# A change to a kernel

A Trainium2 kernel in Tile. Each change is traced through the code before it is run; then its result is given, and at the end why.

## The inputs

From the reference program:

~~~python
kernel_name = 'mk_xattn_seq_d1_seqx_r2_da25b8'
~~~

The reference program's inputs, by name, type and shape:

~~~text
x: float32 [4, 2048, 512]
ctx_1024: float32 [4, 77, 512]
mask_BxSxS2_bk1: bool [4, 2048, 77]
L0_xattn_wq: float32 [512, 512]
L0_xattn_wk: float32 [512, 512]
L0_xattn_wv: float32 [512, 512]
L0_xattn_wo: float32 [512, 512]
L0_xattn_gamma: float32 [512]
L0_xattn_beta: float32 [512]
~~~

## The kernel

This version passes the check below.

~~~python
import contextlib
from contextlib import ExitStack
import concourse.bass as bass
import concourse.tile as tile
from concourse import mybir
from concourse._compat import with_exitstack
F32 = mybir.dt.float32
F32R = mybir.dt.float32r
BF16 = mybir.dt.bfloat16
U8 = mybir.dt.uint8
AF = mybir.ActivationFunctionType
ALU = mybir.AluOpType
AX = mybir.AxisListType
PSUM = bass.MemoryType.PSUM
P = 128
D = 512
H = 16
HD = 32
NK = 77
TAIL_K = 19
NK2 = NK + TAIL_K
NP = H // 2
PW = 160
GH = 4
NG = H // GH
HEADS = [GH * g + j for j in range(GH) for g in range(NG)]
NC_D = D // P
BLK = 256
MASKED = -3.0e38
EPS = 1.0e-5
WARM = 10
NPB = 3
TAILV = 8
LONE = 4
KSCALE = 1.0 / HD**0.5
@with_exitstack
def xattn_layernorm(
    ctx: ExitStack,
    tc: tile.TileContext,
    x: bass.AP,
    xT: bass.AP,
    ctxT: bass.AP,
    mask: bass.AP,
    wq: bass.AP,
    wk: bass.AP,
    wv: bass.AP,
    wo: bass.AP,
    gamma: bass.AP,
    beta: bass.AP,
    out: bass.AP,
):
    nc = tc.nc
    NB = mask.shape[0]
    TPB = mask.shape[2]
    NT = NB * TPB
    NBLK = NT // 2
    ctx.enter_context(tc.manual_schedule())
    const = ctx.enter_context(tc.tile_pool(name="const", bufs=1))
    sb = ctx.enter_context(tc.tile_pool(name="sb", bufs=2))
    ps = ctx.enter_context(tc.tile_pool(name="ps", bufs=8, space=PSUM))
    def bank(name):
        return ps.tile([P, 512], F32, tag="mm", name=name)
    const.tile([P, 96], F32, name="pad")
    wqh = const.tile([P, NC_D, D], F32R, name="wqh")
    wql = const.tile([P, NC_D, D], F32R, name="wql")
    woh = const.tile([P, NC_D, D], F32R, name="woh")
    wol = const.tile([P, NC_D, D], F32R, name="wol")
    kct = const.tile([P, NG, NB, NK2], F32, name="kct")
    vsb = const.tile([NK2, NB, D], F32, name="vsb")
    gam = const.tile([P, D], F32, name="gam")
    bet = const.tile([P, D], F32, name="bet")
    small = const.tile([P, 128], F32, name="small")
    mhalf, mneg, gates = small[:, 0:2], small[:, 2:4], small[:, 4:5]
    pbuf = [const.tile([P, NP, PW], F32, name=f"pbuf{i}") for i in range(NPB)]
    vm = small[:NK2, 64:128].rearrange("p (a r) -> p a r", a=2)
    stage_a = sb.tile([P, 2, NC_D, D], F32, tag="PT", name="stage_a")
    stage_b = sb.tile([P, 2, NC_D, D], F32, tag="PT", name="stage_b")
    ctx_f = sb.tile([P, NC_D, NB, NK2], F32, tag="B", name="ctx_f")
    ctx_h = sb.tile([P, NC_D, NB, NK2], F32R, tag="B", name="ctx_h")
    wvh = [sb.tile([P, D], F32R, tag="o", bufs=6, name=f"wvh{c}") for c in range(NC_D)]
    wv2 = [sb.tile([P, 2, D], F32R, tag=t, name=f"wvl{t}") for t in ("AH", "AL")]
    wvl = [wv2[c // 2][:, c % 2] for c in range(NC_D)]
    ctx_2 = [sb.tile([P, 2, NB, NK2], F32R, tag=t, name=f"ctx_l{t}") for t in ("AH", "AL")]
    ctx_s = [[ctx_h[:, c], ctx_2[c // 2][:, c % 2]] for c in range(NC_D)]
    def wview(w, c):
        return w[c * P : (c + 1) * P, :]
    def split(hi, lo, src):
        nc.scalar.copy(hi, src)
        nc.vector.tensor_tensor(lo, src, hi.bitcast(F32), ALU.subtract)
    def keys_of(h):
        return slice(TAIL_K, NK2) if h % 2 == 0 else slice(0, NK)
    blk, qd, qp, bat, pts = {}, {}, {}, {}, {}
    scs, nmax, sums, bts, at, pas = {}, {}, {}, {}, {}, {}
    xr, od, pos, mvs, rns, vd, ris, oe = {}, {}, {}, {}, {}, {}, {}, {}
    def load_xT(b):
        f = sb.tile([P, NC_D, BLK], F32, tag="xtf", name=f"xtf_{b}")
        nc.sync.dma_start(f, xT[b])
        blk[b] = [None, f]
    def cast_xT(b):
        h = sb.tile([P, NC_D, BLK], F32R, tag="xth", bufs=3, name=f"xth_{b}")
        nc.scalar.copy(h, blk[b][1])
        blk[b][0] = h
    def split_xT(b):
        h, f = blk[b]
        l = sb.tile([P, NC_D, BLK], F32R, tag="xtl", name=f"xtl_{b}")
        eng = nc.vector if b == 1 else nc.gpsimd
        eng.tensor_tensor(l, f, h.bitcast(F32), ALU.subtract)
        blk[b] = [h, l]
    def q_half(b, half):
        h, l = blk[b]
        if half == 0:
            qd[b] = sb.tile([P, NG, BLK], F32, tag="q", name=f"q_{b}")
        pq = bank(f"pq_{b}_{half}")
        for i in range(2):
            m = 2 * half + i
            ms = slice(m * P, (m + 1) * P)
            n = 0
            for c in range(NC_D):
                for w, r in ((wqh, h), (wqh, l), (wql, h)):
                    nc.tensor.matmul(
                        pq[:, i * BLK : (i + 1) * BLK], w[:, c, ms], r[:, c, :], start=(n == 0), stop=(n == 11)
                    )
                    n += 1
        qp[b, half] = pq
    def q_evac(b, half):
        pv = qp.pop((b, half)).rearrange("p (m r) -> p m r", m=2)
        nc.vector.tensor_copy(qd[b][:, 2 * half : 2 * half + 2, :], pv)
    def keys_part(pks, m, cs):
        for c in cs:
            n = 0
            for w, i in ((woh, 0), (woh, 1), (wol, 0)):
                nc.tensor.matmul(
                    pks[m][:, : NB * (NK + 1)],
                    w[:, c, m * P : (m + 1) * P],
                    ctx_s[c][i][:, :, : NK + 1],
                    start=(c == 0 and n == 0),
                    stop=(c == NC_D - 1 and n == 2),
                )
                n += 1
    def keys_evac(pks, m):
        for i, eng in ((m, nc.scalar), (m + 1, nc.vector)):
            pk = pks[i][:, : NB * (NK + 1)].rearrange("p (b k) -> p b k", b=NB)[:, :, :NK]
            for dst, src in ((kct[:, i, :, TAIL_K:], pk), (kct[:, i, :, :TAIL_K], pk[:, :, NK - TAIL_K :])):
                if eng is nc.scalar:
                    eng.activation(dst, src, AF.Copy, scale=KSCALE)
                else:
                    eng.tensor_scalar(dst, src, KSCALE, None, ALU.mult)
    def value_rows():
        vi = sb.tile([NK2, 2, 32], F32, tag="o", bufs=6, name="vi")
        for q0 in range(0, NK2, 32):
            for a, (z0, z1) in enumerate(((NK, NK2), (NK - TAIL_K, NK))):
                nc.vector.memset(vi[q0 : q0 + 32, a], 1.0)
                lo, hi = max(z0, q0), min(z1, q0 + 32)
                if lo < hi:
                    nc.vector.memset(vi[q0 : q0 + 32, a, lo - q0 : hi - q0], 0.0)
        nc.vector.transpose(vm, vi)
    def values(b):
        pv = bank(f"pv_{b}")
        n = 0
        for c in range(NC_D):
            for i, v in ((0, wvh), (0, wvl), (1, wvh)):
                nc.tensor.matmul(pv[:NK2, :], ctx_s[c][i][:, b, :], v[c], start=(n == 0), stop=(n == 11))
                n += 1
        vd[b] = pv
    def values_evac(b):
        pv = vd.pop(b)[:NK2].rearrange("p (q a d) -> p q a d", a=2, d=HD)
        for a in range(2):
            nc.vector.tensor_scalar(
                vsb[:, b].rearrange("p (q a d) -> p q a d", a=2, d=HD)[:, :, a], pv[:, :, a], vm[:, a, 0:1], None, ALU.mult
            )
    def load_wv():
        for c in range(NC_D):
            nc.sync.dma_start(stage_b[:, 0, c], wview(wv, c))
            nc.gpsimd.dma_start(wvh[c], wview(wv, c))
    def gate(src):
        nc.gpsimd.tensor_copy(gates, src)
    def split_wv():
        for c in range(NC_D):
            nc.vector.tensor_tensor(wvl[c], stage_b[:, 0, c], wvh[c].bitcast(F32), ALU.subtract)
    def load_wo():
        for c in range(NC_D):
            nc.sync.dma_start(stage_b[:, 1, c], wview(wo, c))
        nc.gpsimd.dma_start(woh, wo.rearrange("(c p) e -> p c e", p=P))
        nc.sync.dma_start(gam, gamma.to_broadcast((P, D)))
        nc.sync.dma_start(bet, beta.to_broadcast((P, D)))
    def split_wo(c):
        nc.vector.tensor_tensor(wol[:, c], stage_b[:, 1, c], woh[:, c].bitcast(F32), ALU.subtract)
    def load_mask(b):
        m8 = sb.tile([P, TPB, NK], U8, tag="m8", bufs=1, name=f"m8_{b}")
        nc.sync.dma_start(m8, mask[b])
        mb = sb.tile([P, TPB, NK2], BF16, tag="mb", name=f"mb_{b}")
        nz = sb.tile([P, TPB], F32, tag="nz", name=f"nz_{b}")
        bat[b] = (mb, nz, m8)
    def mask_bias(b, ts=slice(0, TPB)):
        mb, nz, m8 = bat[b]
        nc.vector.tensor_scalar(mb[:, ts, TAIL_K:], m8[:, ts], MASKED, None, ALU.mult)
        nc.vector.tensor_copy(mb[:, ts, :TAIL_K], mb[:, ts, NK:])
    def mask_nan(b):
        mb, nz, m8 = bat[b]
        nc.vector.tensor_reduce(nz, m8, AX.X, ALU.min)
        nc.vector.tensor_scalar(nz, nz, 3.0e38, 10.0, ALU.mult, ALU.mult)
        nc.vector.tensor_scalar(nz, nz, 0.0, EPS, ALU.mult, ALU.add)
    def scores(t):
        b = t // 2
        qs = qd[b]
        rs = slice((t % 2) * P, (t % 2) * P + P)
        nmax[t] = sb.tile([P, H], F32, tag="nm", bufs=3, name=f"nm_{t}")
        sums[t] = sb.tile([P, H], F32, tag="sum", bufs=3, name=f"sum_{t}")
        sc = scs[t] = [bank(f"sc_{t}_{j}") for j in range(GH)]
        for g in range(NG):
            for j in range(GH):
                q = slice(HD * j, HD * (j + 1))
                nc.tensor.matmul(
                    sc[j][:, g * NK : (g + 1) * NK],
                    qs[q, g, rs],
                    kct[q, g, t // TPB, keys_of(j)],
                    start=True,
                    stop=True,
                )
    def maxima(t, lo, hi):
        pb = pbuf[t % NPB]
        mb = bat[t // TPB][0]
        nm = nmax[t]
        for h in HEADS[lo:hi]:
            g, j = divmod(h, GH)
            nc.vector.tensor_tensor_reduce(
                pb[:, h // 2, (h % 2) * NK : (h % 2 + 1) * NK],
                scs[t][j][:, g * NK : (g + 1) * NK],
                mb[:, t % TPB, keys_of(h)],
                -1.0,
                3.0e38,
                ALU.add,
                ALU.min,
                accum_out=nm[:, h : h + 1],
            )
    def exps(t, lo, hi):
        pb = pbuf[t % NPB]
        for h in HEADS[lo:hi]:
            nc.scalar.activation(
                pb[:, h // 2, (h % 2) * NK : (h % 2 + 1) * NK],
                pb[:, h // 2, (h % 2) * NK : (h % 2 + 1) * NK],
                AF.Exp,
                bias=nmax[t][:, h : h + 1],
                scale=-1.0,
                accum_out=sums[t][:, h : h + 1],
            )
    def recip(t):
        ris[t] = sb.tile([P, H], F32, tag="ri", bufs=3, name=f"ri_{t}")
        nc.vector.reciprocal(ris[t], sums[t])
    def normalise(t):
        pv = pbuf[t % NPB][:, :, : 2 * NK].rearrange("p q (a k) -> p q a k", a=2)
        rv = ris[t].rearrange("p (q a) -> p q a", a=2)[:, :, :, None]
        nc.gpsimd.tensor_tensor(pv, pv, rv.to_broadcast((P, NP, 2, NK)), ALU.mult)
    def half_view(ap, r):
        return ap.rearrange("p (g r a) -> p g r a", r=2, a=2)[:, :, r]
    def recip_half(t, r):
        if r == 0:
            ris[t] = sb.tile([P, H], F32, tag="ri", bufs=3, name=f"ri_{t}")
        nc.vector.reciprocal(half_view(ris[t], r), half_view(sums[t], r))
    def normalise_half(t, r):
        pv = pbuf[t % NPB].rearrange("p (g r) w -> p g r w", r=2)[:, :, r, : 2 * NK]
        pv = pv.rearrange("p g (a k) -> p g a k", a=2)
        rv = half_view(ris[t], r)[:, :, :, None]
        nc.gpsimd.tensor_tensor(pv, pv, rv.to_broadcast((P, NG, 2, NK)), ALU.mult)
    def transp(t):
        b, tt = divmod(t, 2)
        if tt == 0:
            bts[b] = sb.tile([P, 5, NP, 2, 32], F32, tag="B", name=f"B_{b}")
        nc.vector.transpose(
            bts[b][:, :, :, tt, :].rearrange("p c q r -> p q c r"),
            pbuf[t % NPB].rearrange("p q (c r) -> p q c r", c=5),
        )
    def regroup(b, queues=(nc.sync,)):
        pts[b] = sb.tile([P, 4, 2, NP * 2 * 32], F32, tag="PT", name=f"PT_{b}")
        pt = pts[b]
        bt = bts[b].rearrange("p c q t r -> p c (q t r)")
        n = 0
        for c in range(3):
            src = bt[:, 2:3].to_broadcast((P, 2, NP * 2 * 32)) if c == 2 else bt[:, c : c + 4 : 3]
            for i in range(4):
                queues[n % len(queues)].dma_start(pt[32 * c : 32 * c + 32, i], src[32 * i : 32 * i + 32])
                n += 1
    def av(b):
        pt = pts[b].rearrange("p i a (q t r) -> p i a q t r", q=NP, t=2)
        for i in range(2):
            pas[b, i] = bank(f"pa_{b}_{i}")
        for g in range(NG):
            for j in range(GH):
                h = g * GH + j
                nc.tensor.matmul(
                    pas[b, g // 2][HD * j : HD * (j + 1), (g % 2) * BLK : (g % 2 + 1) * BLK],
                    vsb[:, 2 * b // TPB, HD * h : HD * (h + 1)],
                    pt[:NK2, :, h % 2, h // 2].rearrange("p i t r -> p t i r"),
                    start=True,
                    stop=True,
                )
    def av_hi(b, i):
        if i == 0:
            at[b] = [sb.tile([P, NG, BLK], F32R, tag=t, name=f"{t}_{b}") for t in ("AH", "AL")]
        nc.scalar.copy(at[b][0][:, 2 * i : 2 * i + 2], pas[b, i].rearrange("p (m r) -> p m r", m=2))
    def av_lo(b, i):
        hv = at[b][0][:, 2 * i : 2 * i + 2]
        pv = pas[b, i].rearrange("p (m r) -> p m r", m=2)
        nc.vector.tensor_tensor(at[b][1][:, 2 * i : 2 * i + 2], pv, hv.bitcast(F32), ALU.subtract)
    def av_evac(b):
        for i in range(2):
            av_hi(b, i)
            av_lo(b, i)
    def load_x(t):
        xr[t] = sb.tile([P, D], F32, tag="xr", bufs=4, name=f"xr_{t}")
        nc.sync.dma_start(xr[t], x[t * P : (t + 1) * P, :])
    def o_proj(t):
        b, tt = divmod(t, 2)
        rs = slice(tt * P, tt * P + P)
        ah, al = at[b]
        pos[t] = bank(f"po_{t}")
        for c in range(NC_D):
            for n, (a, w) in enumerate(((ah, woh), (ah, wol), (al, woh))):
                nc.tensor.matmul(
                    pos[t],
                    a[:, c, rs],
                    w[:, c, :],
                    start=(c == 0 and n == 0),
                    stop=(c == NC_D - 1 and n == 2),
                )
    def residual(t):
        b, tt = divmod(t, 2)
        if t >= NT - LONE - 2:
            if tt == 0:
                oe[b] = sb.tile([P, 2, D], F32, tag="xtl", name=f"o_{t}") if b < NBLK - 1 else sb.tile(
                    [P, 2, D], F32, tag="xth", bufs=3, name=f"o_{t}"
                )
            o = od[t] = oe[b][:, tt]
        else:
            o = od[t] = sb.tile([P, D], F32, tag="o", bufs=6, name=f"o_{t}")
        nc.vector.tensor_tensor(o, pos.pop(t), xr.pop(t), ALU.add)
    def moments(t):
        b, tt = divmod(t, 2)
        st = sb.tile([P, 6], F32, tag="st", bufs=3, name=f"st_{t}")
        nc.vector.bn_stats(st, od[t])
        if tt == 0:
            mvs[b] = sb.tile([P, 2, 2], F32, tag="mv", bufs=3, name=f"mv_{b}")
            rns[b] = sb.tile([P, 2, 2], F32, tag="rn", bufs=3, name=f"rn_{b}")
        mv, rn = mvs[b], rns[b]
        nc.vector.bn_aggr(mv[:, tt, :], st)
        nz = bat[t // TPB][1]
        lone = t >= NT - LONE
        if lone or tt == 1:
            j = slice(tt, tt + 1) if lone else slice(0, 2)
            k = (t - tt) % TPB
            nc.gpsimd.tensor_tensor(rn[:, 0, j], mv[:, j, 1], nz[:, k + j.start : k + j.stop], ALU.add)
            nc.gpsimd.tensor_tensor(rn[:, 0, j], rn[:, 0, j], mhalf[:, j], ALU.pow)
            if t < NT - TAILV:
                nc.gpsimd.tensor_tensor(rn[:, 1, :], mv[:, :, 0], rn[:, 0, :], ALU.mult)
                nc.gpsimd.tensor_tensor(rn[:, 1, :], rn[:, 1, :], mneg, ALU.mult)
    def stats(t):
        residual(t)
        moments(t)
    def scale(t):
        o = od[t]
        b, tt = divmod(t, 2)
        mv, rn = mvs[b], rns[b]
        if t >= NT - TAILV:
            nc.vector.scalar_tensor_tensor(o, o, mv[:, tt, 0:1], gam, ALU.subtract, ALU.mult)
            nc.vector.scalar_tensor_tensor(o, o, rn[:, 0, tt : tt + 1], bet, ALU.mult, ALU.add)
        else:
            nc.scalar.activation(o, o, AF.Identity, bias=rn[:, 1, tt : tt + 1], scale=rn[:, 0, tt : tt + 1])
    def affine(t):
        o = od[t]
        nc.gpsimd.tensor_tensor(o, o, gam, ALU.mult)
        nc.gpsimd.tensor_tensor(o, o, bet, ALU.add)
    def store(t):
        nc.sync.dma_start(out[t * P : (t + 1) * P, :], od.pop(t))
    nc.gpsimd.memset(mhalf, -0.5)
    nc.gpsimd.memset(mneg, -1.0)
    for pb in pbuf:
        nc.gpsimd.memset(pb[:, :, 2 * NK :], 0.0)
    warm = const.tile([P, D], BF16, name="warm")
    nc.vector.memset(warm, 0.0)
    pw = bank("pw")
    for i in range(WARM):
        nc.tensor.matmul(pw, warm[:, :P], warm, start=True, stop=True)
    x0f = sb.tile([P, NC_D, BLK], F32, tag="xtf", name="xtf_0")
    x0h = sb.tile([P, NC_D, BLK], F32R, tag="xth", bufs=3, name="xth_0")
    x0l = sb.tile([P, NC_D, BLK], F32R, tag="xtl", name="xtl_0")
    blk[0] = [x0h, x0l]
    qd[0] = sb.tile([P, NG, BLK], F32, tag="q", name="q_0")
    for c in range(NC_D):
        nc.sync.dma_start(x0f[:, c], xT[0, :, c])
        nc.sync.dma_start(stage_a[:, 0, c], wview(wq, c))
    for c in range(0, NC_D, 2):
        nc.sync.dma_start(ctx_f[:, c : c + 2], ctxT[:, c : c + 2])
    for c in range(NC_D):
        nc.sync.dma_start(stage_a[:, 1, c], wview(wk, c))
    load_mask(0)
    load_xT(1)
    value_rows()
    pq0 = [bank(f"pq_0_{m}") for m in range(NG)]
    for c in range(NC_D):
        split(x0h[:, c], x0l[:, c], x0f[:, c])
        split(wqh[:, c], wql[:, c], stage_a[:, 0, c])
        for m in range(NG):
            for n, (w, r) in enumerate(((wqh, x0h), (wqh, x0l), (wql, x0h))):
                nc.tensor.matmul(
                    pq0[m][:, :BLK],
                    w[:, c, m * P : (m + 1) * P],
                    r[:, c, :],
                    start=(c == 0 and n == 0),
                    stop=(c == NC_D - 1 and n == 2),
                )
    for c in range(NC_D):
        split(ctx_s[c][0], ctx_s[c][1], ctx_f[:, c])
        split(woh[:, c], wol[:, c], stage_a[:, 1, c])
    for m in range(0, NG, 2):
        nc.scalar.copy(qd[0][:, m], pq0[m][:, :BLK])
        nc.vector.tensor_copy(qd[0][:, m + 1], pq0[m + 1][:, :BLK])
    pks = [bank(f"pk_{m}") for m in range(NG)]
    for m in range(NG):
        keys_part(pks, m, (0, 1))
    for m in range(NG):
        keys_part(pks, m, (2, 3))
    cast_xT(1)
    split_xT(1)
    q_half(1, 0)
    mask_bias(0, slice(0, 1))
    gate(stage_a[:, 1, NC_D - 1, D - 1 :])
    load_wv()
    for m in range(0, NG, 2):
        keys_evac(pks, m)
    load_xT(2)
    for u in range(0, NT - 3, 2):
        n = u // 2
        m, k = divmod(u, TPB)
        if 3 <= n + 3 < NBLK:
            load_xT(n + 3)
        for t in (u - 4, u - 3):
            if t >= 0:
                load_x(t)
        scores(u)
        maxima(u, 0, H // 2)
        q_evac(n + 1, 0)
        maxima(u, H // 2, H)
        if n + 2 < NBLK:
            cast_xT(n + 2)
        exps(u, 0, 3 * H // 4)
        for v in list(vd):
            values_evac(v)
        if n + 2 < NBLK:
            split_xT(n + 2)
        if u == 0:
            mask_bias(0, slice(1, TPB))
            split_wv()
        if u >= 6:
            o_proj(u - 6)
        for v in {2: (1,)}.get(u, ()):
            values(v)
        q_half(n + 1, 1)
        if u >= 6:
            residual(u - 6)
            moments(u - 6)
        if u:
            transp(u - 1)
            regroup(n - 1)
        if u >= 8:
            scale(u - 8)
            scale(u - 7)
        exps(u, 3 * H // 4, H)
        if u >= 8:
            affine(u - 8)
        q_evac(n + 1, 1)
        if u == 0:
            load_wo()
        if u == 2:
            split_wo(0)
            split_wo(1)
        if k == TPB - 6 and m + 1 < NB:
            load_mask(m + 1)
        if k == TPB - 4 and m + 1 < NB:
            mask_bias(m + 1)
        if k == TPB - 2 and m + 1 < NB:
            mask_nan(m + 1)
        if u + 1 == NT - 3:
            break
        scores(u + 1)
        maxima(u + 1, 0, 3 * H // 4)
        recip(u)
        maxima(u + 1, 3 * H // 4, H)
        exps(u + 1, 0, H // 4)
        normalise(u)
        if u >= 8:
            affine(u - 7)
        for v in list(vd):
            values_evac(v)
        if u >= 4:
            av(n - 2)
            av_hi(n - 2, 0)
            av_hi(n - 2, 1)
        exps(u + 1, H // 4, H)
        if u >= 5:
            o_proj(u - 5)
        if u >= 4:
            av_lo(n - 2, 0)
        if u >= 5:
            residual(u - 5)
        if u >= 4:
            av_lo(n - 2, 1)
        transp(u)
        for v in {0: (0,), 2: (2, 3)}.get(u, ()):
            values(v)
        q_half(n + 2, 0)
        if u >= 5:
            moments(u - 5)
        if u == 0:
            mask_nan(0)
        if u == 2:
            split_wo(2)
            split_wo(3)
        recip(u + 1)
        normalise(u + 1)
        if u >= 8:
            store(u - 8)
            store(u - 7)
    A, L = NT - 3, NBLK - 1
    scores(A)
    maxima(A, 0, H)
    recip(A - 1)
    normalise(A - 1)
    affine(A - 8)
    av(L - 3)
    av_hi(L - 3, 0)
    av_hi(L - 3, 1)
    exps(A, 0, H)
    o_proj(A - 6)
    av_lo(L - 3, 0)
    av_lo(L - 3, 1)
    residual(A - 6)
    scores(A + 1)
    maxima(A + 1, 0, H)
    recip(A)
    transp(A - 1)
    normalise(A)
    exps(A + 1, 0, H)
    moments(A - 6)
    store(A - 9)
    store(A - 8)
    o_proj(A - 5)
    transp(A)
    regroup(L - 1, (nc.sync, nc.sync, nc.gpsimd))
    scores(A + 2)
    maxima(A + 2, 0, H)
    av(L - 2)
    av_hi(L - 2, 0)
    av_hi(L - 2, 1)
    recip(A + 1)
    normalise(A + 1)
    av_lo(L - 2, 0)
    av_lo(L - 2, 1)
    residual(A - 5)
    moments(A - 5)
    load_x(A - 3)
    exps(A + 2, 0, H)
    o_proj(A - 4)
    recip_half(A + 2, 0)
    normalise_half(A + 2, 0)
    residual(A - 4)
    transp(A + 1)
    load_x(A - 2)
    recip_half(A + 2, 1)
    normalise_half(A + 2, 1)
    scale(A - 7)
    scale(A - 6)
    o_proj(A - 3)
    av(L - 1)
    av_hi(L - 1, 0)
    av_hi(L - 1, 1)
    transp(A + 2)
    regroup(L, (nc.sync, nc.scalar, nc.gpsimd))
    av_lo(L - 1, 0)
    av_lo(L - 1, 1)
    moments(A - 4)
    affine(A - 7)
    residual(A - 3)
    load_x(A - 1)
    moments(A - 3)
    o_proj(A - 2)
    residual(A - 2)
    load_x(A)
    moments(A - 2)
    affine(A - 6)
    store(A - 7)
    store(A - 6)
    o_proj(A - 1)
    av(L)
    av_evac(L)
    residual(A - 1)
    load_x(A + 1)
    moments(A - 1)
    o_proj(A)
    scale(A - 5)
    store(A - 5)
    residual(A)
    load_x(A + 2)
    moments(A)
    scale(A - 4)
    store(A - 4)
    o_proj(A + 1)
    residual(A + 1)
    moments(A + 1)
    scale(A - 3)
    scale(A - 2)
    store(A - 3)
    store(A - 2)
    scale(A - 1)
    store(A - 1)
    o_proj(A + 2)
    residual(A + 2)
    moments(A + 2)
    for f in (A, A + 1, A + 2):
        scale(f)
        store(f)
def kernel(
    x,
    ctx_1024,
    mask_BxSxS2_bk1,
    L0_xattn_wq,
    L0_xattn_wk,
    L0_xattn_wv,
    L0_xattn_wo,
    L0_xattn_gamma,
    L0_xattn_beta,
):
    import numpy as np
    import concourse.bacc as bacc
    from concourse.bass_utils import run_bass_kernel_spmd
    x = np.asarray(x)
    c = np.asarray(ctx_1024)
    mk = np.asarray(mask_BxSxS2_bk1)
    B, S, Dm = x.shape
    NKc = c.shape[1]
    N = B * S
    xf = np.ascontiguousarray(x.reshape(N, Dm))
    arrays = {
        "x": xf,
        "xT": np.ascontiguousarray(xf.reshape(N // BLK, BLK, Dm // P, P).transpose(0, 3, 2, 1)),
        "ctxT": np.ascontiguousarray(
            np.concatenate([c, c[:, NK - TAIL_K :]], 1).reshape(B, NK2, Dm // P, P).transpose(3, 2, 0, 1)
        ),
        "mask": np.ascontiguousarray(mk.reshape(B, S // P, P, NKc).transpose(0, 2, 1, 3)),
        "wq": np.ascontiguousarray(L0_xattn_wq),
        "wk": np.ascontiguousarray(L0_xattn_wk),
        "wv": np.ascontiguousarray(L0_xattn_wv),
        "wo": np.ascontiguousarray(L0_xattn_wo),
        "gamma": np.ascontiguousarray(L0_xattn_gamma).reshape(1, Dm),
        "beta": np.ascontiguousarray(L0_xattn_beta).reshape(1, Dm),
    }
    nc = bacc.Bacc("TRN2", target_bir_lowering=False, num_devices=1)
    args = [
        nc.dram_tensor(n, a.shape, mybir.dt.from_np(a.dtype), kind="ExternalInput").ap() for n, a in arrays.items()
    ]
    o = nc.dram_tensor("out", (N, Dm), F32, kind="ExternalOutput").ap()
    with tile.TileContext(nc, schedule_with_timeline_sim=True) as tc:
        xattn_layernorm(tc, *args, o)
    r = run_bass_kernel_spmd(nc, [arrays], core_ids=[0])
    return r.results[0]["out"].reshape(B, S, Dm)
~~~

## The check

Each version is built for the chip and then run in the instruction-level simulator with its race detector on. The run must end, and the outputs must be finite and agree with the reference within bounds. A version can fail by a data race, a semaphore race, a deadlock, NaN or inf, wrong values, a read of memory that it has not written, or a refusal by the build. The simulator fills memory that was never written with NaN and refuses most reads of bytes that still belong to an earlier tile. Tile gives a tile its slot at its first write; tiles of one tag take their slots in the order in which the code first writes them, while other ready work may be reordered; a deadlock over slots is found when the kernel is built.

## Change 1, to the kernel above

~~~diff
--- before.py
+++ after.py
@@ -26,6 +26,7 @@
 HEADS = [GH * g + j for j in range(GH) for g in range(NG)]
 NC_D = D // P
 BLK = 256
+GRP = 2 * BLK
 MASKED = -3.0e38
 EPS = 1.0e-5
 WARM = 10
@@ -77,7 +78,7 @@
     stage_b = sb.tile([P, 2, NC_D, D], F32, tag="PT", name="stage_b")
     ctx_f = sb.tile([P, NC_D, NB, NK2], F32, tag="B", name="ctx_f")
     ctx_h = sb.tile([P, NC_D, NB, NK2], F32R, tag="B", name="ctx_h")
-    wvh = [sb.tile([P, D], F32R, tag="o", bufs=6, name=f"wvh{c}") for c in range(NC_D)]
+    wvh = [sb.tile([P, D], F32R, tag="o", bufs=8, name=f"wvh{c}") for c in range(NC_D)]
     wv2 = [sb.tile([P, 2, D], F32R, tag=t, name=f"wvl{t}") for t in ("AH", "AL")]
     wvl = [wv2[c // 2][:, c % 2] for c in range(NC_D)]
     ctx_2 = [sb.tile([P, 2, NB, NK2], F32R, tag=t, name=f"ctx_l{t}") for t in ("AH", "AL")]
@@ -89,42 +90,44 @@
         nc.vector.tensor_tensor(lo, src, hi.bitcast(F32), ALU.subtract)
     def keys_of(h):
         return slice(TAIL_K, NK2) if h % 2 == 0 else slice(0, NK)
-    blk, qd, qp, bat, pts = {}, {}, {}, {}, {}
+    gx, qd, qp, bat, pts = {}, {}, {}, {}, {}
     scs, nmax, sums, bts, at, pas = {}, {}, {}, {}, {}, {}
-    xr, od, pos, mvs, rns, vd, ris, oe = {}, {}, {}, {}, {}, {}, {}, {}
-    def load_xT(b):
-        f = sb.tile([P, NC_D, BLK], F32, tag="xtf", name=f"xtf_{b}")
-        nc.sync.dma_start(f, xT[b])
-        blk[b] = [None, f]
-    def cast_xT(b):
-        h = sb.tile([P, NC_D, BLK], F32R, tag="xth", bufs=3, name=f"xth_{b}")
-        nc.scalar.copy(h, blk[b][1])
-        blk[b][0] = h
-    def split_xT(b):
-        h, f = blk[b]
-        l = sb.tile([P, NC_D, BLK], F32R, tag="xtl", name=f"xtl_{b}")
-        eng = nc.vector if b == 1 else nc.gpsimd
-        eng.tensor_tensor(l, f, h.bitcast(F32), ALU.subtract)
-        blk[b] = [h, l]
-    def q_half(b, half):
-        h, l = blk[b]
-        if half == 0:
-            qd[b] = sb.tile([P, NG, BLK], F32, tag="q", name=f"q_{b}")
-        pq = bank(f"pq_{b}_{half}")
-        for i in range(2):
-            m = 2 * half + i
-            ms = slice(m * P, (m + 1) * P)
-            n = 0
-            for c in range(NC_D):
-                for w, r in ((wqh, h), (wqh, l), (wql, h)):
-                    nc.tensor.matmul(
-                        pq[:, i * BLK : (i + 1) * BLK], w[:, c, ms], r[:, c, :], start=(n == 0), stop=(n == 11)
-                    )
-                    n += 1
-        qp[b, half] = pq
-    def q_evac(b, half):
-        pv = qp.pop((b, half)).rearrange("p (m r) -> p m r", m=2)
-        nc.vector.tensor_copy(qd[b][:, 2 * half : 2 * half + 2, :], pv)
+    od, pos, mvs, rns, vd, ris = {}, {}, {}, {}, {}, {}
+    def group(g):
+        f = sb.tile([P, NC_D, GRP], F32, tag="xtf", name=f"xtf_{g}")
+        h = sb.tile([P, NC_D, GRP], F32R, tag="xth", name=f"xth_{g}")
+        gx[g] = [h, f.bitcast(F32R), f]
+    def load_xT(g):
+        group(g)
+        nc.sync.dma_start(gx[g][2], xT[g])
+    def cast_xT(g, c):
+        h, l, f = gx[g]
+        nc.scalar.copy(h[:, c : c + 2], f[:, c : c + 2])
+    def split_xT(g, c):
+        h, l, f = gx[g]
+        nc.gpsimd.tensor_tensor(l[:, c : c + 2], f[:, c : c + 2], h[:, c : c + 2].bitcast(F32), ALU.subtract)
+    def q_rows(pq, m, g, rs):
+        h, l, f = gx[g]
+        n = 0
+        for c in range(NC_D):
+            for w, r in ((wqh, h), (wqh, l), (wql, h)):
+                nc.tensor.matmul(pq, w[:, c, m * P : (m + 1) * P], r[:, c, rs], start=(n == 0), stop=(n == 11))
+                n += 1
+    def q_visit(g, m):
+        if g and m == 0:
+            qd[g] = sb.tile([P, NG, GRP], F32, tag="q", name=f"q_{g}")
+        pq = qp[g, m] = bank(f"pq_{g}_{m}")
+        if g:
+            q_rows(pq, m, g, slice(0, GRP))
+        else:
+            for i in range(2):
+                q_rows(pq[:, i * BLK : (i + 1) * BLK], m + i, 0, slice(BLK, GRP))
+    def q_evac(g, m):
+        pq = qp.pop((g, m))
+        if g:
+            nc.vector.tensor_copy(qd[g][:, m, :], pq)
+        else:
+            nc.vector.tensor_copy(qd[0][:, m : m + 2, BLK:], pq.rearrange("p (m r) -> p m r", m=2))
     def keys_part(pks, m, cs):
         for c in cs:
             n = 0
@@ -146,7 +149,7 @@
                 else:
                     eng.tensor_scalar(dst, src, KSCALE, None, ALU.mult)
     def value_rows():
-        vi = sb.tile([NK2, 2, 32], F32, tag="o", bufs=6, name="vi")
+        vi = sb.tile([NK2, 2, 32], F32, tag="o", bufs=8, name="vi")
         for q0 in range(0, NK2, 32):
             for a, (z0, z1) in enumerate(((NK, NK2), (NK - TAIL_K, NK))):
                 nc.vector.memset(vi[q0 : q0 + 32, a], 1.0)
@@ -201,9 +204,8 @@
         nc.vector.tensor_scalar(nz, nz, 3.0e38, 10.0, ALU.mult, ALU.mult)
         nc.vector.tensor_scalar(nz, nz, 0.0, EPS, ALU.mult, ALU.add)
     def scores(t):
-        b = t // 2
-        qs = qd[b]
-        rs = slice((t % 2) * P, (t % 2) * P + P)
+        qs = qd[t // 4]
+        rs = slice((t % 4) * P, (t % 4) * P + P)
         nmax[t] = sb.tile([P, H], F32, tag="nm", bufs=3, name=f"nm_{t}")
         sums[t] = sb.tile([P, H], F32, tag="sum", bufs=3, name=f"sum_{t}")
         sc = scs[t] = [bank(f"sc_{t}_{j}") for j in range(GH)]
@@ -270,7 +272,7 @@
             bts[b][:, :, :, tt, :].rearrange("p c q r -> p q c r"),
             pbuf[t % NPB].rearrange("p q (c r) -> p q c r", c=5),
         )
-    def regroup(b, queues=(nc.sync,)):
+    def regroup(b, queues=(nc.sync,), between=None):
         pts[b] = sb.tile([P, 4, 2, NP * 2 * 32], F32, tag="PT", name=f"PT_{b}")
         pt = pts[b]
         bt = bts[b].rearrange("p c q t r -> p c (q t r)")
@@ -280,6 +282,8 @@
             for i in range(4):
                 queues[n % len(queues)].dma_start(pt[32 * c : 32 * c + 32, i], src[32 * i : 32 * i + 32])
                 n += 1
+            if between and c == 1:
+                between()
     def av(b):
         pt = pts[b].rearrange("p i a (q t r) -> p i a q t r", q=NP, t=2)
         for i in range(2):
@@ -307,8 +311,8 @@
             av_hi(b, i)
             av_lo(b, i)
     def load_x(t):
-        xr[t] = sb.tile([P, D], F32, tag="xr", bufs=4, name=f"xr_{t}")
-        nc.sync.dma_start(xr[t], x[t * P : (t + 1) * P, :])
+        od[t] = sb.tile([P, D], F32, tag="o", bufs=8, name=f"o_{t}")
+        nc.sync.dma_start(od[t], x[t * P : (t + 1) * P, :])
     def o_proj(t):
         b, tt = divmod(t, 2)
         rs = slice(tt * P, tt * P + P)
@@ -324,16 +328,7 @@
                     stop=(c == NC_D - 1 and n == 2),
                 )
     def residual(t):
-        b, tt = divmod(t, 2)
-        if t >= NT - LONE - 2:
-            if tt == 0:
-                oe[b] = sb.tile([P, 2, D], F32, tag="xtl", name=f"o_{t}") if b < NBLK - 1 else sb.tile(
-                    [P, 2, D], F32, tag="xth", bufs=3, name=f"o_{t}"
-                )
-            o = od[t] = oe[b][:, tt]
-        else:
-            o = od[t] = sb.tile([P, D], F32, tag="o", bufs=6, name=f"o_{t}")
-        nc.vector.tensor_tensor(o, pos.pop(t), xr.pop(t), ALU.add)
+        nc.vector.tensor_tensor(od[t], pos.pop(t), od[t], ALU.add)
     def moments(t):
         b, tt = divmod(t, 2)
         st = sb.tile([P, 6], F32, tag="st", bufs=3, name=f"st_{t}")
@@ -380,20 +375,19 @@
     pw = bank("pw")
     for i in range(WARM):
         nc.tensor.matmul(pw, warm[:, :P], warm, start=True, stop=True)
-    x0f = sb.tile([P, NC_D, BLK], F32, tag="xtf", name="xtf_0")
-    x0h = sb.tile([P, NC_D, BLK], F32R, tag="xth", bufs=3, name="xth_0")
-    x0l = sb.tile([P, NC_D, BLK], F32R, tag="xtl", name="xtl_0")
-    blk[0] = [x0h, x0l]
-    qd[0] = sb.tile([P, NG, BLK], F32, tag="q", name="q_0")
+    group(0)
+    x0h, x0l, x0f = (a[:, :, :BLK] for a in gx[0])
+    x1h, x1l, x1f = (a[:, :, BLK:] for a in gx[0])
+    qd[0] = sb.tile([P, NG, GRP], F32, tag="q", name="q_0")
     for c in range(NC_D):
-        nc.sync.dma_start(x0f[:, c], xT[0, :, c])
+        nc.sync.dma_start(x0f[:, c], xT[0, :, c, :BLK])
         nc.sync.dma_start(stage_a[:, 0, c], wview(wq, c))
     for c in range(0, NC_D, 2):
         nc.sync.dma_start(ctx_f[:, c : c + 2], ctxT[:, c : c + 2])
     for c in range(NC_D):
         nc.sync.dma_start(stage_a[:, 1, c], wview(wk, c))
     load_mask(0)
-    load_xT(1)
+    nc.sync.dma_start(x1f, xT[0, :, :, BLK:])
     value_rows()
     pq0 = [bank(f"pq_0_{m}") for m in range(NG)]
     for c in range(NC_D):
@@ -412,62 +406,71 @@
         split(ctx_s[c][0], ctx_s[c][1], ctx_f[:, c])
         split(woh[:, c], wol[:, c], stage_a[:, 1, c])
     for m in range(0, NG, 2):
-        nc.scalar.copy(qd[0][:, m], pq0[m][:, :BLK])
-        nc.vector.tensor_copy(qd[0][:, m + 1], pq0[m + 1][:, :BLK])
+        nc.scalar.copy(qd[0][:, m, :BLK], pq0[m][:, :BLK])
+        nc.vector.tensor_copy(qd[0][:, m + 1, :BLK], pq0[m + 1][:, :BLK])
     pks = [bank(f"pk_{m}") for m in range(NG)]
     for m in range(NG):
         keys_part(pks, m, (0, 1))
     for m in range(NG):
         keys_part(pks, m, (2, 3))
-    cast_xT(1)
-    split_xT(1)
-    q_half(1, 0)
+    split(x1h, x1l, x1f)
+    q_visit(0, 0)
     mask_bias(0, slice(0, 1))
     gate(stage_a[:, 1, NC_D - 1, D - 1 :])
     load_wv()
     for m in range(0, NG, 2):
         keys_evac(pks, m)
-    load_xT(2)
+    load_xT(1)
+    NGRP = NT // 4
+    early = {0: [(0, 2)], 1: [(1, 0), (1, 1)], 2: [(1, 2), (1, 3)]}
+    casts = {0: [(1, 0), (1, 2)], 2: [(2, 0), (2, 2)]}
+    def visits(u):
+        return early.get(u) or [divmod(u + 5, 4)] * (u + 5 < 4 * NGRP)
+    def pieces(u):
+        return casts.get(u) or [((u + 8) // 4, u % 4)] * (u + 8 < 4 * NGRP)
+    evac = [(0, 0)]
     for u in range(0, NT - 3, 2):
         n = u // 2
         m, k = divmod(u, TPB)
-        if 3 <= n + 3 < NBLK:
-            load_xT(n + 3)
         for t in (u - 4, u - 3):
             if t >= 0:
                 load_x(t)
         scores(u)
         maxima(u, 0, H // 2)
-        q_evac(n + 1, 0)
+        for q in evac:
+            q_evac(*q)
         maxima(u, H // 2, H)
-        if n + 2 < NBLK:
-            cast_xT(n + 2)
+        for q in pieces(u):
+            cast_xT(*q)
         exps(u, 0, 3 * H // 4)
         for v in list(vd):
             values_evac(v)
-        if n + 2 < NBLK:
-            split_xT(n + 2)
+        for q in pieces(u):
+            split_xT(*q)
         if u == 0:
             mask_bias(0, slice(1, TPB))
             split_wv()
         if u >= 6:
             o_proj(u - 6)
-        for v in {2: (1,)}.get(u, ()):
+        for v in {4: (1,), 6: (3,)}.get(u, ()):
             values(v)
-        q_half(n + 1, 1)
+        for q in visits(u):
+            q_visit(*q)
         if u >= 6:
             residual(u - 6)
             moments(u - 6)
         if u:
             transp(u - 1)
-            regroup(n - 1)
+            g = (u + 10) // 4
+            regroup(n - 1, between=(lambda: load_xT(g)) if u % 4 == 2 and 2 <= g < NGRP else None)
         if u >= 8:
             scale(u - 8)
             scale(u - 7)
         exps(u, 3 * H // 4, H)
         if u >= 8:
             affine(u - 8)
-        q_evac(n + 1, 1)
+        for q in visits(u):
+            q_evac(*q)
         if u == 0:
             load_wo()
         if u == 2:
@@ -505,9 +508,13 @@
         if u >= 4:
             av_lo(n - 2, 1)
         transp(u)
-        for v in {0: (0,), 2: (2, 3)}.get(u, ()):
+        for v in {2: (0,), 4: (2,)}.get(u, ()):
             values(v)
-        q_half(n + 2, 0)
+        evac = visits(u + 1)
+        for q in evac:
+            q_visit(*q)
+        if u == 0:
+            load_xT(2)
         if u >= 5:
             moments(u - 5)
         if u == 0:
@@ -641,7 +648,7 @@
     xf = np.ascontiguousarray(x.reshape(N, Dm))
     arrays = {
         "x": xf,
-        "xT": np.ascontiguousarray(xf.reshape(N // BLK, BLK, Dm // P, P).transpose(0, 3, 2, 1)),
+        "xT": np.ascontiguousarray(xf.reshape(N // GRP, GRP, Dm // P, P).transpose(0, 3, 2, 1)),
         "ctxT": np.ascontiguousarray(
             np.concatenate([c, c[:, NK - TAIL_K :]], 1).reshape(B, NK2, Dm // P, P).transpose(3, 2, 0, 1)
         ),
~~~

### Trace

1. The diff, hunk by hunk.
 - `GRP = 512` is new.
 - Tag "o" goes from 6 to 8 slots, for `wvh`, `vi` and the row tiles.
 - `blk`, `xr` and `oe` go. `group`, `load_xT`, `cast_xT`, `split_xT`, `q_rows`, `q_visit` and `q_evac` work on 512-row groups; "xtf", "xth" and "q" double in bytes, "xth" drops from 3 to 2 slots, "xtl" goes. The low part overwrites `f` through a bitcast.
 - `scores` indexes `qd[t // 4]`.
 - `regroup` gains `between`, called after eight of its DMAs.
 - `load_x` loads straight into `od[t]` under tag "o"; `residual` adds in place; tag "xr" goes.
 - The startup uses views of group 0, and q is evacuated into `qd[0][:, m, :BLK]`.
 - The loop gets `visits`, `pieces`, `evac`, new load points, and a new timing for `values`: {2: 0}, {4: 2} in the second half, {4: 1}, {6: 3} in the first half. Before it was {0: 0}, {2: (2, 3)} second and {2: 1} first.
 - The host's xT is reshaped by GRP.

2. Space. The indices of `values` imply NB = 4. In bytes per partition, const holds 384 + 32768 + 6144 + 8192 + 4096 + 512 + 15360 + 1024 = 68480. In sb, PT is 32768, B 20480, and AH and AL 16384 together. The changed tags were 12288 (o) + 8192 (xtf) + 12288 (xth) + 8192 (xtl) + 8192 (q) + 8192 (xr) = 57344, and are now 4 × 16384 = 65536. The sum is 203648 plus mask and small tiles, about 8400 at TPB = 2048 / 128 = 16, so about 212030. The Trainium skill's SBUF page gives about 208 KiB usable, 212992 bytes. At TPB = 16 it fits, narrowly.

3. Group q visits. u=0: the startup makes `q_visit(0, 0)`, evacuated in `scores(0)`'s half through `evac = [(0, 0)]`. Then `visits(0)` is (0, 2), giving chunks 2 and 3 of rows 256:512, evacuated in the same half. `visits(1)` is (1,0), (1,1); `visits(2)` is (1,2), (1,3), both evacuated at u=2. `visits(3)` is divmod(8, 4) = (2, 0). `scores(4)` reads `qd[1]` after all four chunks. At u=4, `visits(4)` is (2,1), `visits(5)` (2,2), `visits(6)` (2,3), evacuated before `scores(8)`. The writes cover every chunk before the reads. Each output is one bank: 512 fp32 = 2 KiB.

4. Does the cast come before the visits? `pieces(0)` casts and splits group 1, all four chunks, before `visits(1)`. `pieces(2)` handles group 2 before `visits(3)`; `load_xT(2)` is coded at u=0 second half, ahead of it. `pieces(4)` is (3, 0) and `pieces(6)` is (3, 2); group 3 is loaded at u=2 by (2+10)//4 = 3. The lambda captures `g`, but it runs inside the `regroup` call, so the value is current. For group 2, "xtf" reuses group 0's slot, whose last reads are the (0, 2) matmuls at u=0, coded earlier. The overwriting subtract reads and writes the same elements in step; the cast of those chunks reads them earlier and feeds the subtract. No failure here.

5. Tag "o" order: `vi`, four `wvh`, then o_0, o_1 (u=4), o_2 (u=6) fill eight. o_3 takes `vi`'s slot, released by the transpose at startup. o_4 at u=8 needs `wvh`, read up to `values(3)` at u=6, which lies earlier in the code. That order is sound provided `values(3)` can run.

6. `values` moves later, so the tiles it reads live longer. It reads `ctx_s[c][i]`, that is `ctx_h` (tag "B") and `ctx_2` (tags "AH", "AL"), and `wvl`, views of `wv2` (tags "AH", "AL"). All have the pool's 2 slots. Are those slots wanted before the last call, `values(3)` at u=6 first half?

7. Tag "AH": `ctx_2[0]` is first written by the `split(ctx_s[c][0], ctx_s[c][1], ...)` loop, `wv2[0]` by `split_wv()` at u=0. Both slots are taken. The third tile is `at[0][0]`, first written by `av_hi(n - 2, 0)` at u=4, b=0. It needs a release of `ctx_2[0]` or `wv2[0]`. Each release waits on all readers: `values(b)` reads both for every b, with `ctx_2[c // 2]` for i=1 and `wvl[c]` in the second product. So both are held until `values(3)`.

8. Can `values(3)` run before `at[0]` is written? At u=6 the code has `o_proj(u - 6)`, that is `o_proj(0)`, and only then `for v in {4: (1,), 6: (3,)}.get(u, ())`. `o_proj(0)` reads `ah, al = at[0]`. It goes ahead of `values(3)` on TensorE in code order. If the scheduler were allowed to lift ready work, `pv_3` and `po_0` are both tag "mm", and `po_0` is first written before `pv_3` in the code, so that first-write order holds. `po_0` needs `at[0]`, `at[0]` needs an AH slot, the slot needs `values(3)`, and `values(3)` needs `po_0` to be written first. The circle closes.

9. In the earlier version `values(2)` and `values(3)` were coded at u=2, before `av_hi` at u=4, so AH came free ahead of its use. The move itself causes the circle.

10. Tag "B" shows a second instance. `ctx_f` goes free after the splits and B_0 takes it at u=0. B_1, first written by `transp(2)` at u=2 second half, needs `ctx_h`, read until `values(3)`. VectorE would stall at u=2; `maxima(5)` writes `pbuf[2]`, which `transp(2)` must read first, and the banks of `scores(5)` wait for `maxima(5)`. With eight banks in order, the later `pv_3` stays behind as well. So the stall may appear even before AH.

11. Remaining places. `values(0)` at u=2 is evacuated at u=4 first half, before `av(0)`, so `vsb` would be ready. "PT": PT_1 at u=4 needs `stage_b`, whose last reads are `split_wo(2)` and `split_wo(3)` at u=2; this is settled earlier. In the tail, `load_x` writes `od` before `residual` adds in place, and `o_proj` writes only `pos`.

12. Weighing: the slot circle on AH/AL, and the earlier one on B, depends only on code order, so it is met on every schedule. The space margin is the only other open item and its sum fits at TPB = 16. The forecast is a deadlock over slots, found at build.

Verdict before the run: it deadlocks (chance of passing: 3 in 100).

### Result

The version deadlocked.

~~~text
DeadlockException: Deadlock detected!
Tile AH_0_891 (needed by I-893, InstTensorCopy from kernel.py::304) is waiting for a slot of tag 'AH' of pool 'sb' (bufs=2); all of that tag's slots are held by ctx_lAH_89, wvlAH_87.
If the tiles on a line above must be live at the same time, raise bufs= for their tag or give some of them another tag.
  line 668, in kernel: with tile.TileContext(nc, schedule_with_timeline_sim=True) as tc:
~~~

## Trying a fix

Steps 6 to 8 found this: `AH_0_891`, written by I-893 at line 304 in `av_hi`, waits for `ctx_lAH_89` or `wvlAH_87`, held for `values(3)` behind `o_proj(0)`. Step 10's `B_1` sets the tighter limit, so both schedule dictionaries need the earlier timing; more AH slots would leave it.

~~~diff
--- before.py
+++ after.py
@@ -453,5 +453,5 @@
         if u >= 6:
             o_proj(u - 6)
-        for v in {4: (1,), 6: (3,)}.get(u, ()):
+        for v in {2: (1,)}.get(u, ()):
             values(v)
         for q in visits(u):
@@ -509,5 +509,5 @@
             av_lo(n - 2, 1)
         transp(u)
-        for v in {2: (0,), 4: (2,)}.get(u, ()):
+        for v in {0: (0,), 2: (2, 3)}.get(u, ()):
             values(v)
         evac = visits(u + 1)
~~~

`values(3)` now precedes every write of `at[0]`, and `transp(2)` waits only for TensorE work that no longer needs it. The new risk is banks: `pv_0` and two q chunks plus `scores(2)` hold seven, as do `pv_2`, `pv_3`, one chunk and `scores(4)`, within eight. Tag "o" peaks at eight live rows in the tail. The hidden risks are the narrow SBUF total and the in-place low part; they weigh less than the closed circle. Chance of passing: 85 in 100.

The patched version was refused by the build.

~~~text
DOES NOT COMPILE: [INTERNAL_ERROR] [NCC_INLA001] Unhandled exception with message: === BIR verification failed ===
Reason: Instruction output is consumed by FP32r matmult I-151 but is not rounded to FP32r
Instruction: I-112
Opcode: DMACopy
Instruction Source: (DMACopy: I-112)Source Kernel "kernel:"File "kernel.py",line 383
Output index: 0
Argument AP:
Access Pattern: [[2048,128],[1,256]]
Offset: 0
Memory Location: {xtf_0_109}@SB<0,171008>(128x8192)#Internal DebugInfo: <xtf_0_109||[128, 4, 512]>
[cut]
~~~

### A second try, on top of the first

The run reports no deadlock; the build now refuses a fault of the change that the deadlock hid. `DMACopy` I-112, line 383, fills `xtf_0_109`, the first `x0f` chunk, as F32. `group` passes those bytes as `f.bitcast(F32R)`, and matmul I-151 reads that location as FP32r. The check evidently does not credit the subtract that overwrites them; every `load_xT` group has the same alias. The low part needs its own F32R tile. A group tile takes 8192 bytes, so two slots each for `f` and `l` would raise step 2's total to about 228400. One slot each keeps it. `l` then needs the split after the old group's last visit and before the new group's first: at u=0 and whenever u % 4 is 2. All loads of `f` already follow there. The message is cut.

~~~diff
--- before.py
+++ after.py
@@ -95,7 +95,8 @@
     od, pos, mvs, rns, vd, ris = {}, {}, {}, {}, {}, {}
     def group(g):
-        f = sb.tile([P, NC_D, GRP], F32, tag="xtf", name=f"xtf_{g}")
+        f = sb.tile([P, NC_D, GRP], F32, tag="xtf", bufs=1, name=f"xtf_{g}")
+        l = sb.tile([P, NC_D, GRP], F32R, tag="xtl", bufs=1, name=f"xtl_{g}")
         h = sb.tile([P, NC_D, GRP], F32R, tag="xth", name=f"xth_{g}")
-        gx[g] = [h, f.bitcast(F32R), f]
+        gx[g] = [h, l, f]
     def load_xT(g):
         group(g)
@@ -446,6 +447,4 @@
         for v in list(vd):
             values_evac(v)
-        for q in pieces(u):
-            split_xT(*q)
         if u == 0:
             mask_bias(0, slice(1, TPB))
@@ -457,4 +456,7 @@
         for q in visits(u):
             q_visit(*q)
+        if (u == 0 or u % 4 == 2) and (u + 6) // 4 < NGRP:
+            for c in (0, 2):
+                split_xT((u + 6) // 4, c)
         if u >= 6:
             residual(u - 6)
~~~

Only the subtracts write the tile that the matmuls read, and they write F32R, so no F32 DMA reaches an FP32r operand. The total is unchanged. With one slot each, group 3 splits at u=6 after visit (2,3) and before (3,0); its load at u=2 follows the split of group 2, and group 4's load at u=6 follows that of group 3. A wait of GpSimdE on TensorE is new but points only to earlier code. Later verifier complaints remain possible. Chance of passing: 85 in 100.

The patched version passed the check.

The patch cures the fault for the check, not run on a chip. It gives up the in-place low part, the second slot of "xtf", the later `values` and the split of each later group ahead of its predecessor's last visit. Two claims of the first try are false. "sets the tighter limit": `B_0` is free after `regroup(0)`. "waits only for TensorE work": `transp(2)` needs that release, a wait on DMAs, and it reads what `normalise(2)` wrote on GpSimdE.

## Why change 1 failed

For the slots, the rule from the first message and the code is that, where no other slot of the tag can come free, a slot's last reader must not depend on the tile waiting for it. Before the change, `values(3)` was coded at u=2, ahead of `av_hi`. The way back through `po_0` and `pv_3` is read from the code; the message prints only the waiter and its holders.

For the bytes, the rule from the second message is that a write which the build counts as consumed by an FP32r matmul must round to FP32r. Here the subtract that overwrites the same bytes did not excuse the F32 DMA, although the matmuls are ordered after the subtract; the refusal does not show that wrong numbers would be read. Before the change, the low part had its own F32R tile under "xtl".

On a chip. The build stops while the instructions are being ordered, so no program exists and nothing reaches a chip.

The trace in hindsight. The first deadlock was forecast by the right cause. Steps 7 and 8 decided it, and step 9 correctly compares the older timing.

Step 10 is false: "B_1 ... needs `ctx_h`". `B_0` takes the slot of `ctx_f` and is free after `regroup(0)` in the first half of u=2, before `transp(2)` in the second half, so `B_1` can take that slot. Step 12 repeats it: "the earlier one on B" does not exist.

Step 4 ends its account of the overwriting subtract with "No failure here". The order of the accesses is sound, but the build refuses the alias. So step 12's "the space margin is the only other open item" is false too.

The sums of step 2 (68480, 57344, 65536, 203648) recount correctly. The patched version spends the same 65536 bytes on the changed tags, with one slot each for "xtf" and "xtl", and passed. The allocation therefore fits.

To carry over. When a change moves the last reader of startup tiles that share a tag with later loop tiles, check that this reader does not depend, directly or through its engine's order or another tag, on the tile that waits for the slot. Coding the reader before that tile's first write is the plain way, if the slots that the reader itself needs (here the bank of `pv_3`) come free before that too. Before blaming another tag, check whether a newer tile there has already freed its slot. When a change reuses a buffer through a bitcast, check every writer of that tile against the dtype that its readers demand.
